# A change to a kernel

A Trainium2 kernel in raw Bass. Each change is traced through the code before it is run; then its result is given, and at the end why.

## The inputs

From the reference program:

~~~python
kernel_name = 'mk_recurrent_d1_jaxref_r8_9edaf7'
_drawn_inputs = setup_inputs
def setup_inputs(seed: int=0):
    np.random.seed(seed)
    _w = jnp.asarray
    def _L0_attn_setup():
        import jax, jax.numpy as jnp
        import numpy as np
        import math
        B, S, D = (1, 256, 512)
        H, KV, HD = (32, 8, 128)
        GROUPS = H // KV
        SYS_LEN, IMG_LEN = (35, 72)
        ENH, SUP = (1.5, 0.5)
        ROPE_BASE = 10000.0
        def _rope_cos_sin(seq_len, dtype):
            inv_freq = 1.0 / ROPE_BASE ** (jnp.arange(0, HD, 2, dtype=jnp.float32) / HD)
            pos = jnp.arange(seq_len, dtype=jnp.float32)
            freqs = pos[:, None] * inv_freq[None, :]
            emb = jnp.concatenate([freqs, freqs], axis=-1)
            return (jnp.cos(emb).astype(dtype), jnp.sin(emb).astype(dtype))
        def _rotate_half(x):
            x1, x2 = (x[..., :HD // 2], x[..., HD // 2:])
            return jnp.concatenate([-x2, x1], axis=-1)
        key = jax.random.key(seed)
        ks = jax.random.split(key, 5)
        scale = 0.02
        return {'hidden_states': jax.random.normal(ks[0], (B, S, D), dtype=jnp.float32), 'wq': jax.random.normal(ks[1], (H * HD, D), dtype=jnp.float32) * scale, 'wk': jax.random.normal(ks[2], (KV * HD, D), dtype=jnp.float32) * scale, 'wv': jax.random.normal(ks[3], (KV * HD, D), dtype=jnp.float32) * scale, 'wo': jax.random.normal(ks[4], (D, H * HD), dtype=jnp.float32) * scale}
    _L0_attn_in = _L0_attn_setup()
    def _L0_ffn_setup():
        import jax, jax.numpy as jnp
        import numpy as np
        LORA_SCALE = 16.0 / jnp.sqrt(16.0)
        TOP_K = 2
        key = jax.random.key(seed)
        k1, k2, k3, k4 = jax.random.split(key, 4)
        B_, S, D, O, E, R = (4, 256, 512, 512, 4, 16)
        x = jax.random.normal(k1, (B_, S, D), dtype=jnp.float32)
        router_w = jax.random.normal(k2, (E, D), dtype=jnp.float32) * 0.02
        A = jax.random.normal(k3, (E, R, D), dtype=jnp.float32) * 0.02
        B = jax.random.normal(k4, (O,), dtype=jnp.float32)
        B = jax.random.normal(k4, (E, O, R), dtype=jnp.float32) * 0.02
        return {'x': x, 'router_w': router_w, 'A': A, 'B': B}
    _L0_ffn_in = _L0_ffn_setup()
    _d = {'L0_attn_hidden_states': _L0_attn_in['hidden_states'], 'L0_attn_wq': _L0_attn_in['wq'], 'L0_attn_wk': _L0_attn_in['wk'], 'L0_attn_wv': _L0_attn_in['wv'], 'L0_attn_wo': _L0_attn_in['wo'], 'L0_ffn_router_w': _L0_ffn_in['router_w'], 'L0_ffn_A': _L0_ffn_in['A'], 'L0_ffn_B': _L0_ffn_in['B']}
    _x0 = _d['L0_attn_hidden_states']
    _d['L0_attn_hidden_states'] = jax.random.normal(jax.random.fold_in(jax.random.key(seed), 1), (8, 256, 512), dtype=_x0.dtype)
    del _x0
    return _d
def setup_inputs(seed=0):
    import zlib
    import numpy as np
    out = dict(_drawn_inputs(seed))
    spreads = {}
    factors = {'L0_attn_wq': 8.0,
     'L0_attn_wk': 8.0,
     'L0_attn_wv': 8.0,
     'L0_attn_wo': 8.0,
     'L0_ffn_router_w': 8.0,
     'L0_ffn_A': 8.0,
     'L0_ffn_B': 8.0}
    for name, (base, spread) in spreads.items():
        noise = np.random.default_rng([zlib.crc32(name.encode()), seed]).standard_normal(out[name].shape)
        drawn = base * np.exp(spread * noise) if base else spread * noise
        out[name] = jnp.asarray(drawn.astype(out[name].dtype))
    for name, factor in factors.items():
        out[name] = (out[name] * factor).astype(out[name].dtype)
    return out
~~~

## The kernel

This version passes the check below. Parts that the changes do not touch are left out, as marked.

~~~python
from contextlib import ExitStack
import numpy as np
import concourse.bass as bass
from concourse import mybir
F32 = mybir.dt.float32
F32R = mybir.dt.float32r
ALU = mybir.AluOpType
ACT = mybir.ActivationFunctionType
AX = mybir.AxisListType
P = 128
BATCHES, SEQ, DM = 8, 256, 512
HEADS, KV_HEADS, HD = 32, 8, 128
GROUP = HEADS // KV_HEADS
EXPERTS, RANK = 4, 16
# ... lines 15 to 18 left out
TOKENS = BATCHES * SEQ
TILES = TOKENS // P
BLOCK = 2 * SEQ
BLOCKS = TOKENS // BLOCK
BLOCK_TILES = BLOCK // P
# ... lines 24 to 28 left out
WK, WQ, WV, WO = 0, 1, 5, 6
CHUNKS = 10
AR = EXPERTS * RANK + EXPERTS
ER = EXPERTS * RANK
T_COSQ, T_SINQ, T_COSK, T_SINK, T_MASK, T_RATIO, T_IDENT = 0, 256, 512, 768, 1024, 1280, 1408
T_COLS = 1536
K, H0, H1, H2, H3 = range(5)
KINDS = ["k", "h0", "h1", "h2", "h3"]
BUF = {K: 0, H0: 1, H1: 1, H2: 0, H3: 1}
V = 5
WRITTEN = 8
FINAL = UNITS - BLOCKS
LAST = UNITS - 1
# ... lines 42 to 44 left out
def build(nc, x, w_seq, a_r, b_t, tables, out):
# ... lines 46 to 49 left out
    with ctx:
        def sb(name, shape, dt=F32, scope=ctx):
            return scope.enter_context(nc.sbuf_tensor(name, shape, dt))
        def pb(name, shape):
            return ctx.enter_context(nc.psum_tensor(name, shape, F32))
        def sem(name):
            return ctx.enter_context(nc.semaphore(name))
# ... lines 57 to 59 left out
        x_sb = sb("x_sb", [P, TILES, DM], F32, x_scope)
# ... lines 61 to 76 left out
        b_raw = sb("b_raw", [P, DM])
# ... lines 78 to 82 left out
        w_hi = sb("w_hi", [P, CHUNKS, 512], F32R)
# ... lines 84 to 88 left out
        v_hi = sb("v_hi", [P, BLOCK_TILES, HD], F32R)
        v_lo = sb("v_lo", [P, BLOCK_TILES, HD], F32R)
# ... lines 91 to 94 left out
        v_T = sb("v_T", [P, BLOCK])
        tab = sb("tab", [P, T_COLS])
        raw = sb("raw", [P, 2, 512])
        row_min = sb("row_min", [P, 2, 4])
        row_sum = sb("row_sum", [P, 4])
        row_inv = sb("row_inv", [P, 4])
        zero = sb("zero", [P, 1])
# ... lines 102 to 107 stand in the diff
        pT_hi = sb("pT_hi", [P, 2, ROWS], F32R)
        pT_lo = sb("pT_lo", [P, 2, ROWS], F32R)
        ident = tab[:, T_IDENT:T_IDENT + P]
        bank_a = pb("bank_a", [P, 512])
        bank_b = pb("bank_b", [P, 512])
        pair = [pb("pair0", [P, 2, 512]), pb("pair1", [P, 2, 512])]
        pv_ps = pb("pv_ps", [P, 512])
# ... lines 115 to 124 stand in the diff
        land_in = [sem(f"land_in{c}") for c in range(len(landing))]
        ar_in = sem("ar_in")
        b_in = sem("b_in")
        bhi_done = sem("bhi_done")
        blo_done = sem("blo_done")
        gmhi_done = sem("gmhi_done")
        stat_done = sem("stat_done")
        aggr_done = sem("aggr_done")
# ... lines 133 to 138 stand in the diff
        xlo_done = sem("xlo_done")
        arhi_done = sem("arhi_done")
        ar_done = sem("ar_done")
        gate_step = sem("gate_step")
# ... lines 143 to 150 left out
        whi_done = sem("whi_done")
        zero_done = sem("zero_done")
        w_ready = [sem(f"w_ready{c}") for c in range(CHUNKS)]
# ... lines 154 to 161 left out
        vT_done = sem("vT_done")
        vhi_done = sem("vhi_done")
        v_ready = sem("v_ready")
# ... lines 165 to 178 left out
        o_done = sem("o_done")
# ... lines 180 to 184 left out
        X_FIRST = 2 * BLOCK_TILES
# ... lines 186 to 196 left out
        for what, _ in steps[len(places):]:
# ... lines 198 to 210 left out
        def wait_side(eng, uses):
            if uses > SIDE_X:
                eng.wait_ge(side_out, uses - SIDE_X)
            elif uses:
                eng.wait_ge(xlo_done, X_FIRST + uses)
# ... lines 216 to 218 left out
        block = ctx.enter_context(nc.Block())
        def is_unit(u, n):
            return isinstance(u, int) and u == n
        def value(eng, v):
            return v if isinstance(v, int) else eng.snap(v)
        def slots(eng, u):
            return {c: value(eng, 4 * u + c) for c in range(-3, 8)}
        def units(eng, u):
            return [value(eng, u + c) if c else u for c in range(4)]
        @block.sync
# ... lines 229 to 240 stand in the diff
            def load_chunk(g, c):
                before = (c - 2) % CHUNKS
                sp.wait_ge(w_ready[before], value(sp, g + 1 if c >= 2 else g))
                sp.dma_start(raw[:, c % 2, :], w_seq[value(sp, g * CHUNKS + c), :, :]).then_inc(raw_in[c % 2], 16)
# ... lines 245 to 253 left out
            for r in range(2):
                sp.wait_ge(gate_out[r], 16 * TILES // 2)
            def load_xg(t, s):
                for dst, src in zip(xg[s], (x_t, g_dram)):
                    sp.dma_start(dst, src[t, :, :]).then_inc(xg_in[s], 16)
# ... lines 259 to 277 left out
            sp.wait_ge(out_done, 16 * TILES)
        @block.gpsimd
        def _(pool):
# ... lines 281 to 284 left out
            def inverse_std(b, t=None):
                s = slice(BLOCK_TILES * b, BLOCK_TILES * (b + 1)) if t is None else slice(t, t + 1)
                n = BLOCK_TILES if t is None else 1
                pool.wait_ge(vareps_done, BLOCK_TILES + b if t is None else t + 1)
                nc.gpsimd.tensor_tensor(rstd[:, s], meanvar[:, s, 1], minus_half[:, 0:n], ALU.pow).then_inc(rstd_done, 1)
            def split(g, c):
                r = c % 2
                pool.wait_ge(raw_in[r], value(pool, 16 * (CHUNKS // 2 * g + c // 2 - 2)))
                nc.gpsimd.tensor_tensor(w_hi[:, c, :], raw[:, r, :], zero[:, 0:1].to_broadcast([P, 512]),
                                        ALU.add).then_inc(whi_done, 1)
                pool.wait_ge(whi_done, value(pool, CHUNKS * g + c + 1))
# ... lines 296 to 307 stand in the diff
            def add_residual(t, s):
# ... lines 309 to 347 stand in the diff
                    if c2 is not None:
                        sin_product(H1, c2)
                        sin_product(H2, c2)
                    if g_next is None and i > 0:
# ... lines 352 to 355 left out
                    if i == 2 and g_next is not None:
                        pool.wait_ge(proj_done[H2], old)
                        split(g_next, WQ + 2)
                        pool.wait_ge(proj_done[H3], old)
# ... lines 360 to 362 left out
                    if i == 1 and g_next is not None:
                        pool.wait_ge(proj_done[K], old)
                        split(g_next, WK)
                        pool.wait_ge(proj_done[H0], old)
                        split(g_next, WQ)
                    if c3 is not None:
                        sin_product(K, c3)
                        sin_product(H0, c3)
                    if i == 2 and g_next is not None:
                        pool.wait_ge(proj_done[V], old)
                        split(g_next, WV)
                    if g_next is None:
# ... lines 375 to 380 stand in the diff
            add_residual(TILES - 3, 1)
        def three_pass(dst, w, x0):
            for c in range(DC):
                for n, (a, xs) in enumerate(((0, xT_hi), (0, xT_lo), (1, xT_hi))):
                    mm = nc.tensor.matmul(dst, w(a, c), xs[:, c, bass.ds(x0, BLOCK)], start=(c == 0 and n == 0),
                                          stop=(c == DC - 1 and n == 2))
            return mm
        def turn_x(t, bank):
            nc.tensor.wait_ge(norm_done, t + 1)
            for c in range(DC):
                mm = nc.tensor.transpose(bank[:, c * P:(c + 1) * P], x_sb[:, t, c * P:(c + 1) * P], ident)
            mm.then_inc(xpose_done, 1)
        def pe_side(u, j, p):
# ... lines 394 to 400 left out
            tiles = max(0, 4 * u - 1)
# ... lines 402 to 404 left out
            t0 = BLOCK_TILES * i
# ... lines 406 to 409 left out
            elif what == "ar":
# ... lines 411 to 413 left out
                three_pass(o_ps[0:AR, :], lambda w, c: (ar_hi, ar_lo)[w][:, c, :], BLOCK * i).then_inc(side_ps, 1)
            elif what == "mt":
                for t in range(BLOCK_TILES):
                    mm = nc.tensor.transpose(o_ps[:, AR * t:AR * (t + 1)], mid_T[:, t * P:(t + 1) * P],
                                             ident[0:AR, 0:AR])
                mm.then_inc(side_ps, 1)
            elif what == "gt":
# ... lines 421 to 423 left out
                for t in range(BLOCK_TILES):
                    mm = nc.tensor.transpose(o_ps[0:ER, t * P:(t + 1) * P], mid[:, t0 + t, 0:ER], ident)
                mm.then_inc(side_ps, 1)
            else:
                t = i % BLOCK_TILES
                nc.tensor.matmul(o_ps[:, :], gm_T[:, t * P:(t + 1) * P], b_hi[:, :], start=True, stop=False)
                nc.tensor.matmul(o_ps[:, :], gm_T[0:ER, t * P:(t + 1) * P], b_lo, start=False, stop=True)\
                    .then_inc(side_ps, 1)
        def project(kind, bank, chunk, x0, weights):
# ... lines 433 to 441 stand in the diff
            k0, k1 = slice(SEQ * b, SEQ * b + P), slice(SEQ * b, SEQ * b + SEQ)
            late = slice(SEQ * b + P, SEQ * b + SEQ)
            for h in range(2):
                head = 2 * hp + h
# ... lines 446 to 448 left out
                for n, (a, k) in enumerate(((q_hi, k_hi), (q_hi, k_lo), (q_lo, k_hi))):
                    mm = nc.tensor.matmul(ps[:, h, 2 * P:], a[:, head, late], k[:, k1], start=(n == 0), stop=(n == 2))
            mm.then_inc(scores_done, 1)
        def turn_probs(j):
            ps = pair[j % 2]
            for h in range(2):
                for s in range(ROWS // P):
                    mm = nc.tensor.transpose(ps[:, h, s * P:(s + 1) * P], probs[:, j % 2, h, s * P:(s + 1) * P], ident)
            mm.then_inc(pT_ps, 1)
        def prob_value(j):
# ... lines 459 to 462 left out
            for i, (dst, v, kb, p, c) in enumerate(parts):
                mm = nc.tensor.matmul(dst, v[:, 2 * b + kb, :], p[:, :, c:c + (P if kb else SEQ)], start=(i == 0), stop=(i == 5))
            mm.then_inc(pv_done, 1)
        def output_heads(b, t, bank, heads):
            rows = slice(SEQ * b + P * t, SEQ * b + P * (t + 1))
            for h in heads:
                for i, (a, w) in enumerate(((attn_hi, w_hi), (attn_hi, w_lo), (attn_lo, w_hi))):
                    mm = nc.tensor.matmul(bank, a[:, h, rows], w[:, WO + h, :], start=(h == 0 and i == 0),
                                          stop=(h == GROUP - 1 and i == 2))
            return mm
        def bank_free(kind, count):
            nc.tensor.wait_ge(cos_done[kind], count)
# ... lines 475 to 479 left out
        def output_tile(b, t, attn, before, weights=None, uses=0):
# ... lines 481 to 489 left out
        def pe_unit(u):
            pe = nc.tensor
            first, last, ahead = is_unit(u, 0), is_unit(u, LAST), not (is_unit(u, LAST) or is_unit(u, LAST - 1))
# ... lines 493 to 564 left out
            if not last:
                if ahead:
                    bank_free(K, c3)
                else:
                    pe.wait_ge(vT_done, c2)
                turn_v()
            if not last:
                bank_free(*((H0, c3) if ahead else (H3, c2)))
# ... lines 573 to 615 stand in the diff
            pe_unit(LAST - 1)
            pe_unit(LAST)
            n = 4 * UNITS
            for t in range(2):
                output_heads(1, t, pair[0][:, t, :], range(0, 2))
            pe.wait_ge(attn_ready, n)
            for t in range(2):
                output_heads(1, t, pair[0][:, t, :], range(2, GROUP)).then_inc(o_done, 1)
        def x_high(t, bank):
            nc.scalar.wait_ge(xpose_done, t + 1)
            nc.scalar.activation(xT_hi[:, :, t * P:(t + 1) * P], bank.rearrange("p (c t) -> p c t", c=DC),
                                 ACT.Copy).then_inc(xhi_done, 1)
# ... lines 628 to 630 left out
        def act_side(u, j, p):
# ... lines 632 to 660 left out
        def swap_halves(kind, bank, count, before, before_count):
            act = nc.scalar
            act.wait_ge(proj_done[kind], count)
            if before is not None:
                act.wait_ge(sum_done[before], before_count)
            r = rot[:, BUF[kind], :]
            half = HD // 2
            nc.scalar.activation(r[0:half, :], bank[half:HD, :], ACT.Copy)
            nc.scalar.activation(r[half:HD, :], bank[0:half, :], ACT.Copy).then_inc(rot_done[kind], 1)
        def q_high(kind, count, used):
            act = nc.scalar
            act.wait_ge(sum_done[kind], count)
            if used is not None:
                act.wait_ge(scores_done, used)
            nc.scalar.activation(q_hi[:, kind - H0, :], cosx[:, BUF[kind], :], ACT.Copy).then_inc(qhi_done[kind], 1)
        def k_high(count, used):
            act = nc.scalar
            act.wait_ge(sum_done[K], count)
# ... lines 679 to 696 stand in the diff
            nc.scalar.activation(probs[:, j % 2, :, 0:P], pair[j % 2][:, :, P:2 * P], ACT.Copy).then_inc(hilo_done, 1)
        def exponents(j, done):
            act = nc.scalar
            act.wait_ge(masked_done, done)
            for h in range(2):
                for qt in range(2):
                    s = probs[:, j % 2, h, P * qt:P * qt + P * (qt + 1)]
                    i = 2 * h + qt
                    a = nc.scalar.activation(s, s, ACT.Exp, bias=row_min[:, j % 2, i:i + 1], scale=-1.0,
                                             accum_out=row_sum[:, i:i + 1])
            a.then_inc(exp_done, 1)
        def normalise_rows(j, done):
            act = nc.scalar
            act.wait_ge(inv_done, done)
            for h in range(2):
                for qt in range(2):
                    s = probs[:, j % 2, h, P * qt:P * qt + P * (qt + 1)]
                    i = 2 * h + qt
                    a = nc.scalar.activation(s, s, ACT.Copy, scale=row_inv[:, i:i + 1])
            a.then_inc(probs_ready, 1)
        def rows_high(j, done, before):
            act = nc.scalar
            act.wait_ge(pT_ps, done)
            if before is not None:
                act.wait_ge(pv_done, before)
            nc.scalar.activation(pT_hi[:, :, :], pair[j % 2][:, :, 0:ROWS], ACT.Copy).then_inc(pThi_done, 1)
        def attn_high(j, done, old):
            act = nc.scalar
            act.wait_ge(pv_done, done)
            if old is not None:
                act.wait_ge(o_done, old)
            nc.scalar.activation(attn_hi[:, 2 * (j % 2):2 * (j % 2) + 2, SEQ * (j // 2):SEQ * (j // 2 + 1)],
                                 pv_ps[:, :].rearrange("p (h q) -> p h q", h=2), ACT.Copy).then_inc(attnhi_done, 1)
        def act_unit(u):
            first, last, ahead = is_unit(u, 0), is_unit(u, LAST), not (is_unit(u, LAST) or is_unit(u, LAST - 1))
# ... lines 732 to 779 left out
            if not last:
                exponents(0, n4[5])
                low_scores(1, n4[6])
                normalise_rows(0, n4[5])
            attn_high(3, n4[4], None if first else n4[0])
# ... lines 785 to 825 stand in the diff
            low_scores(1, 2)
# ... lines 827 to 833 stand in the diff
            act_unit(LAST)
        def statistics(tiles, count):
            dve = nc.vector
            for t in tiles:
                ins = nc.vector.bn_stats(stats[:, t % BLOCK_TILES, :], x_sb[:, t, :])
            ins.then_inc(stat_done, 1)
            dve.wait_ge(stat_done, count)
            for t in tiles:
                ins = nc.vector.bn_aggr(meanvar[:, t, :], stats[:, t % BLOCK_TILES, :])
            ins.then_inc(aggr_done, 1)
# ... lines 844 to 859 stand in the diff
            nc.vector.tensor_tensor(xT_lo[:, :, s], bank.rearrange("p (c t) -> p c t", c=DC),
                                    xT_hi[:, :, s].bitcast(F32), ALU.subtract).then_inc(xlo_done, 1)
        def split_ar():
# ... lines 863 to 872 left out
        def dve_side(u, j, p):
# ... lines 874 to 902 left out
        def route_choose():
# ... lines 904 to 925 left out
            tt(gate[:, :, :], logits, wide(gmax[:, :]), ALU.subtract).then_inc(gate_shift, 1)
        def route_weigh():
# ... lines 928 to 934 left out
            for e in range(EXPERTS):
                m = mid[:, :, RANK * e:RANK * (e + 1)]
                ins = tt(m, m, gate[:, :, e].unsqueeze(2).to_broadcast([P, TILES, RANK]), ALU.mult)
            ins.then_inc(gm_done, 1)
        def cos_product(kind, bank, count, old=None, old_count=None):
# ... lines 940 to 945 stand in the diff
                                    tab[:, s:s + SEQ].unsqueeze(1).to_broadcast([P, 2, SEQ]),
                                    ALU.mult).then_inc(cos_done[kind], 1)
        def rotate(kind, count):
            nc.vector.wait_ge(sin_done[kind], count)
            nc.vector.wait_ge(cos_done[kind], count)
            dst = k_full[:, :] if kind == K else cosx[:, BUF[kind], :]
            nc.vector.tensor_tensor(dst, cosx[:, BUF[kind], :], rot[:, BUF[kind], :], ALU.add)\
                .then_inc(sum_done[kind], 1)
        def q_low(kind, count):
            nc.vector.wait_ge(qhi_done[kind], count)
            h = kind - H0
            nc.vector.tensor_tensor(q_lo[:, h, :], cosx[:, BUF[kind], :], q_hi[:, h, :].bitcast(F32), ALU.subtract)\
                .then_inc(q_ready[kind], 1)
# ... lines 959 to 967 stand in the diff
            s = (slice(None), slice(2 * (j % 2), 2 * (j % 2) + 2), slice(SEQ * (j // 2), SEQ * (j // 2 + 1)))
            nc.vector.tensor_tensor(attn_lo[s], pv_ps[:, :].rearrange("p (h q) -> p h q", h=2),
                                    attn_hi[s].bitcast(F32), ALU.subtract).then_inc(attn_ready, 1)
        def rows_low(j, done):
            nc.vector.wait_ge(pThi_done, done)
            nc.vector.tensor_tensor(pT_lo[:, :, :], pair[j % 2][:, :, 0:ROWS], pT_hi[:, :, :].bitcast(F32),
                                    ALU.subtract).then_inc(pT_ready, 1)
        def mask_rows(j, done):
# ... lines 976 to 995 left out
        def row_inverse(done):
            nc.vector.wait_ge(exp_done, done)
            nc.vector.reciprocal(row_inv[:, :], row_sum[:, :]).then_inc(inv_done, 1)
        def add_tile(tile, done, start=False, final=None, bank=None, xg_set=None, tail=False):
# ... lines 1000 to 1009 left out
            dve.wait_ge(xg_in[xg_set], value(dve, 32 * (final // 2 + 1)) if xg_set < 2 else 32)
            nc.vector.tensor_tensor(y, y, xg[xg_set][1], ALU.mult).then_inc(y_gated, 1)
# ... lines 1012 to 1015 left out
        def dve_unit(u):
            first, last, ahead = is_unit(u, 0), is_unit(u, LAST), not (is_unit(u, LAST) or is_unit(u, LAST - 1))
# ... lines 1018 to 1020 left out
            def tile_in(b, t):
                k = 2 * b + t
                back = 4 if b else 0
                final = 4 * (u - FINAL) + k - back if closing and not (u == FINAL and b) else None
                add_tile(value(nc.vector, (4 * u + k - back + TILES) % TILES), value(nc.vector, 4 * u + k + 1 - back),
                         start=isinstance(u, int) and u - b < BLOCKS, final=final, bank=(o_ps, bank_b)[t][:, :], xg_set=t)
# ... lines 1027 to 1041 stand in the diff
            row_inverse(n4[3])
            if not last:
# ... lines 1044 to 1051 stand in the diff
                cos_product(H2, bank_b, c2)
            dve_side(u, 1, 2)
            if not last:
                q_low(H1, c2)
# ... lines 1056 to 1089 left out
            attn_low(3, n4[4])
            tile_in(0, 1)
            if ahead:
                rotate(H0, c3)
# ... lines 1094 to 1142 stand in the diff
                dve_unit(u)
            n = 4 * UNITS
            for i in range(2):
                t = TILES - 2 + i
                add_tile(t, n - 1 + i, final=t, bank=pair[0][:, i, :], xg_set=2 * i, tail=True)
def kernel(**inputs):
# ... lines 1149 to 1154 left out
    w_seq = np.ascontiguousarray(np.concatenate(
# ... lines 1156 to 1160 left out
    b_t = np.ascontiguousarray(np.asarray(inputs["L0_ffn_B"]).transpose(0, 2, 1).reshape(EXPERTS * RANK, DM))
# ... lines 1162 to 1171 left out
    tables = np.concatenate([cos, sin, cos * fold, sin * fold, mask, ratio, np.eye(P)], axis=1).astype(f32)
# ... lines 1173 to 1180 left out
~~~

## The check

Each version is built for the chip and then run in the instruction-level simulator with its race detector on. The run must end, and the outputs must be finite and agree with the reference within bounds. A version can fail by a data race, a semaphore race, a deadlock, NaN or inf, wrong values, a read of memory that it has not written, or a refusal by the build. The simulator fills memory that was never written with NaN and refuses most reads of bytes that still belong to an earlier tile.

## Change 1, to the kernel above

~~~diff
--- before.py
+++ after.py
@@ -102,6 +102,7 @@
         stats = sb("stats", [P, BLOCK_TILES, 6])
         meanvar = sb("meanvar", [P, TILES, 2])
         rstd = sb("rstd", [P, TILES])
+        shift = sb("shift", [P, TILES])
         minus_half = sb("minus_half", [P, BLOCK_TILES])
         attn_hi = sb("attn_hi", [P, GROUP, BLOCK], F32R)
         attn_lo = sb("attn_lo", [P, GROUP, BLOCK], F32R)
@@ -115,10 +116,13 @@
         o_ps = pb("o_ps", [P, 512])
         probs_flat = probs[:, :, :, :].rearrange("p i h k -> p (i h k)")
         landing = [raw[:, 0, :], raw[:, 1, :], v_T[:, :]] + [probs_flat[:, 512 * i:512 * (i + 1)] for i in range(3)]
-        first_banks = [pair[0][:, 0, :], pair[0][:, 1, :], pair[1][:, 0, :], pair[1][:, 1, :],
-                       pair[1][:, 0, :], pair[1][:, 1, :], pv_ps[:, :], o_ps[:, :]]
+        first_banks = [pair[0][:, 0, :], pair[0][:, 1, :], pair[1][:, 0, :], pair[1][:, 1, :]] + \
+                      [pair[0][:, 0, :], pair[0][:, 1, :]] * 2
+        FIRST_V, FIRST_H3 = pair[1][:, 0, :], pair[1][:, 1, :]
+        FIRST = (WK, WQ, WQ + 1, WQ + 2, WV, WQ + 3)
         mid_flat = mid[:, :, :].rearrange("p t r -> p (t r)")
         xg = [(mid_flat[:, 0:DM], mid_flat[:, DM:2 * DM]), (raw[:, 0, :], raw[:, 1, :]), (rot[:, 0, :], cosx[:, 0, :])]
+        ident_in = sem("ident_in")
         tables_in = sem("tables_in")
         x_in = [sem(f"x_in{b}") for b in range(BLOCKS)]
         x0_in = [sem(f"x0_in{t}") for t in range(BLOCK_TILES)]
@@ -133,6 +137,7 @@
         vareps_done = sem("vareps_done")
         half_done = sem("half_done")
         rstd_done = sem("rstd_done")
+        shift_done = sem("shift_done")
         norm_done = sem("norm_done")
         xpose_done = sem("xpose_done")
         xhi_done = sem("xhi_done")
@@ -229,12 +234,17 @@
         def _(sp):
             for t in range(BLOCK_TILES):
                 sp.dma_start(x_sb[:, t, :], x_t[t, :, :]).then_inc(x0_in[t], 16)
-            for c in range(len(landing)):
+            for c in range(WQ + 1):
+                sp.dma_start(landing[c], w_seq[c, :, :]).then_inc(land_in[c], 16)
+            sp.dma_start(tab[:, 0:T_IDENT], tables[:, 0:T_IDENT]).then_inc(tables_in, 16)
+            for c in range(WQ + 1, len(landing)):
                 sp.dma_start(landing[c], w_seq[c, :, :]).then_inc(land_in[c], 16)
             for b in range(1, BLOCKS):
                 sp.dma_start(x_sb[:, BLOCK_TILES * b:BLOCK_TILES * (b + 1), :],
                              x_t[BLOCK_TILES * b:BLOCK_TILES * (b + 1), :, :].rearrange("t p d -> p t d"))\
                   .then_inc(x_in[b], 16)
+            for half in range(2):
+                sp.dma_start(b_raw[ER * half:ER * (half + 1), :], b_t).then_inc(b_in, 16)
             for c in range(WO, WO + 2):
                 sp.wait_ge(w_ready[c - WO], 1)
                 sp.dma_start(raw[:, c % 2, :], w_seq[c, :, :]).then_inc(raw_in[c % 2], 16)
@@ -296,12 +306,14 @@
                 nc.gpsimd.tensor_tensor(w_lo[:, c, :], raw[:, r, :], w_hi[:, c, :].bitcast(F32),
                                         ALU.subtract).then_inc(w_ready[c], 1)
             def first_low(c):
-                pool.wait_ge(whi_done, c + 1)
+                pool.wait_ge(whi_done, FIRST.index(c) + 1)
                 nc.gpsimd.tensor_tensor(w_lo[:, c, :], landing[c], w_hi[:, c, :].bitcast(F32), ALU.subtract)\
                     .then_inc(w_ready[c], 1)
             def sin_product(kind, count):
                 s = T_SINK if kind == K else T_SINQ
                 v = rot[:, BUF[kind], :].rearrange("p (b t) -> p b t", b=2)
+                if is_unit(count, 1):
+                    pool.wait_ge(tables_in, 16)
                 pool.wait_ge(rot_done[kind], count)
                 nc.gpsimd.tensor_tensor(v, v, tab[:, s:s + SEQ].unsqueeze(1).to_broadcast([P, 2, SEQ]),
                                         ALU.mult).then_inc(sin_done[kind], 1)
@@ -309,39 +321,19 @@
                 y = y_sum[:, t, :]
                 pool.wait_ge(y_gated, t + 1)
                 nc.gpsimd.tensor_tensor(y, y, xg[s][0], ALU.add).then_inc(y_final, 1)
-            for t in range(BLOCK_TILES):
-                inverse_std(0, t)
-            for c in range(WQ + 2):
-                first_low(c)
-            inverse_std(1)
-            first_low(WQ + 2)
-            pool.wait_ge(tables_in, 16)
-            sin_product(K, 1)
-            first_low(WV)
-            sin_product(H0, 1)
-            first_low(WQ + 3)
-            sin_product(H1, 1)
-            sin_product(H2, 1)
-            sin_product(H3, 1)
-            sin_product(H0, 2)
-            inverse_std(2)
-            sin_product(K, 2)
             def group(g, g_next):
-                first = is_unit(g, 0)
+                first = 1 if is_unit(g, 0) else 0
                 u0 = value(pool, 4 * g)
                 old = None if g_next is None else value(pool, u0 + 4)
-                for i in range(BLOCKS):
+                for i in range(first, BLOCKS):
                     c2 = None if g_next is None and i == 3 else value(pool, u0 + i + 2)
                     c3 = None if g_next is None and i >= 2 else value(pool, u0 + i + 3)
                     if g_next is None and i > 0:
                         add_residual(4 * i - 2, 0)
                     if i == 0:
-                        if not first:
-                            pool.wait_ge(o_done, value(pool, 4 * u0))
+                        pool.wait_ge(o_done, value(pool, 4 * u0))
                         split(g, WO)
                         split(g, WO + 1)
-                        if first:
-                            inverse_std(3)
                     if i == 2 and g_next is not None:
                         pool.wait_ge(proj_done[H1], old)
                         split(g_next, WQ + 1)
@@ -375,6 +367,37 @@
                         add_residual(4 * i, 0)
                         if i < 3:
                             add_residual(4 * i + 1, 1)
+            def pool_opening():
+                inverse_std(0, 0)
+                inverse_std(0, 1)
+                inverse_std(0, 2)
+                first_low(WK)
+                inverse_std(0, 3)
+                first_low(WQ)
+                first_low(WQ + 1)
+                inverse_std(1)
+                sin_product(K, 1)
+                first_low(WQ + 2)
+                sin_product(H0, 1)
+                first_low(WV)
+                inverse_std(2)
+                first_low(WQ + 3)
+                sin_product(H1, 1)
+                sin_product(H2, 1)
+                sin_product(H3, 1)
+                inverse_std(3)
+                sin_product(H0, 2)
+                sin_product(K, 2)
+                split(0, WO)
+                split(0, WO + 1)
+                sin_product(H1, 2)
+                sin_product(H2, 2)
+                split(0, WO + 2)
+                split(0, WO + 3)
+                sin_product(H3, 2)
+                sin_product(K, 3)
+                sin_product(H0, 3)
+            pool_opening()
             group(0, 1)
             loop(pool, 1, KV_HEADS - 1, lambda g: group(g, pool.snap(g + 1)))
             group(KV_HEADS - 1, None)
@@ -433,9 +456,9 @@
             nc.tensor.wait_ge(w_ready[chunk], weights)
             three_pass(bank[:, :], lambda w, c: (w_hi, w_lo)[w][:, chunk, c * P:(c + 1) * P], x0)\
                 .then_inc(proj_done[kind], 1)
-        def turn_v():
+        def turn_v(bank=bank_a):
             for t in range(BLOCK_TILES):
-                mm = nc.tensor.transpose(bank_a[:, t * P:(t + 1) * P], v_T[:, t * P:(t + 1) * P], ident)
+                mm = nc.tensor.transpose(bank[:, t * P:(t + 1) * P], v_T[:, t * P:(t + 1) * P], ident)
             mm.then_inc(vt_ps, 1)
         def scores(j):
             b, hp, ps = j // 2, j % 2, pair[j % 2]
@@ -573,43 +596,43 @@
             output_tile(0, 1, n4[2], n4[0] if last else None)
         @block.tensor
         def _(pe):
-            pe.wait_ge(tables_in, 16)
-            def keep_clock(columns, times):
+            pe.wait_ge(ident_in, 16)
+            def keep_clock(times):
                 for _ in range(times):
-                    nc.tensor.matmul(o_ps[:, 0:columns], ident, tab[:, 0:columns], start=True, stop=True)
-            keep_clock(512, 2)
+                    nc.tensor.matmul(o_ps[:, 0:P], ident, ident, start=True, stop=True)
+            keep_clock(8)
             for t in range(BLOCK_TILES):
                 turn_x(t, first_banks[t])
-                keep_clock(P, 2)
-            keep_clock(512, 1)
+                keep_clock(2)
+            keep_clock(4)
             pe.wait_ge(xlo_done, BLOCK_TILES)
             project(K, bank_a, WK, 0, 1)
             project(H0, bank_b, WQ, 0, 1)
             project(H1, pv_ps, WQ + 1, 0, 1)
             project(H2, o_ps, WQ + 2, 0, 1)
-            bank_free(K, 1)
-            project(V, bank_a, WV, 0, 1)
             turn_x(4, first_banks[4])
             turn_x(5, first_banks[5])
-            bank_free(H0, 1)
-            project(H3, bank_b, WQ + 3, 0, 1)
+            project(V, FIRST_V, WV, 0, 1)
+            pe.wait_ge(xlo_done, 5)
+            turn_x(6, first_banks[6])
+            pe.wait_ge(xlo_done, 6)
+            turn_x(7, first_banks[7])
+            project(H3, FIRST_H3, WQ + 3, 0, 1)
+            pe.wait_ge(vT_done, 1)
+            bank_free(H1, 1)
+            turn_v(pv_ps)
+            pe.wait_ge(xlo_done, X_FIRST)
             for kind in (K, H0, H1):
                 pe.wait_ge(q_ready[kind], 1)
             scores(0)
-            bank_free(H1, 1)
-            turn_x(6, first_banks[6])
-            bank_free(H2, 1)
-            turn_x(7, first_banks[7])
-            pe.wait_ge(vT_done, 1)
-            turn_v()
-            pe.wait_ge(xlo_done, X_FIRST)
+            bank_free(H0, 1)
+            project(H0, bank_b, WQ, BLOCK, 1)
+            bank_free(K, 1)
+            project(K, bank_a, WK, BLOCK, 1)
             bank_free(H3, 1)
-            project(H0, bank_b, WQ, BLOCK, 1)
             for kind in (H2, H3):
                 pe.wait_ge(q_ready[kind], 1)
             scores(1)
-            pe.wait_ge(v_ready, 1)
-            project(K, bank_a, WK, BLOCK, 1)
             for u in range(WRITTEN):
                 pe_unit(u)
             loop(pe, WRITTEN, LAST - 1, pe_unit)
@@ -679,18 +702,18 @@
             if used is not None:
                 act.wait_ge(scores_done, used)
             nc.scalar.activation(k_hi, k_full[:, :], ACT.Copy).then_inc(qhi_done[K], 1)
-        def copy_vT(count, before_count):
+        def copy_vT(count, before_count, bank=bank_a):
             act = nc.scalar
             act.wait_ge(proj_done[V], count)
             if before_count is not None:
                 act.wait_ge(vt_ps, before_count)
-            nc.scalar.activation(v_T[:, :], bank_a[:, :], ACT.Copy).then_inc(vT_done, 1)
-        def v_high(count, used):
+            nc.scalar.activation(v_T[:, :], bank[:, :], ACT.Copy).then_inc(vT_done, 1)
+        def v_high(count, used, bank=bank_a):
             act = nc.scalar
             act.wait_ge(vt_ps, count)
             if used is not None:
                 act.wait_ge(pv_done, used)
-            nc.scalar.activation(v_hi[:, :, :], bank_a[:, :].rearrange("p (k d) -> p k d", k=BLOCK_TILES),
+            nc.scalar.activation(v_hi[:, :, :], bank[:, :].rearrange("p (k d) -> p k d", k=BLOCK_TILES),
                                  ACT.Copy).then_inc(vhi_done, 1)
         def low_scores(j, done):
             nc.scalar.wait_ge(scores_done, done)
@@ -785,41 +808,51 @@
             if not last:
                 v_high(c2, n4[4])
                 exponents(1, n4[6])
-        @block.scalar
-        def _(act):
-            nc.scalar.dma_start(tab[:, :], tables).then_inc(tables_in, 16)
-            for half in range(2):
-                nc.scalar.dma_start(b_raw[ER * half:ER * (half + 1), :], b_t).then_inc(b_in, 16)
-            def first_high(c):
-                nc.scalar.wait_ge(land_in[c], 16)
-                nc.scalar.activation(w_hi[:, c, :], landing[c], ACT.Copy).then_inc(whi_done, 1)
-            for t in range(BLOCK_TILES - 1):
-                x_high(t, first_banks[t])
+        def x_shifted(t0, t1, count):
+            nc.scalar.wait_ge(shift_done, count)
+            for t in range(t0, t1):
+                nc.scalar.activation(x_sb[:, t, :], x_sb[:, t, :], ACT.Identity, bias=shift[:, t:t + 1],
+                                     scale=rstd[:, t:t + 1]).then_inc(norm_done, 1)
+        def first_high(c):
+            nc.scalar.wait_ge(land_in[c], 16)
+            nc.scalar.activation(w_hi[:, c, :], landing[c], ACT.Copy).then_inc(whi_done, 1)
+        def weights_split():
+            for c in (WQ + 2, WQ + 3, WV):
+                nc.scalar.wait_ge(w_ready[c], 1)
+        def act_opening():
+            x_shifted(0, 1, 1)
+            x_shifted(1, 2, 2)
+            x_high(0, first_banks[0])
             first_high(WK)
-            x_high(BLOCK_TILES - 1, first_banks[BLOCK_TILES - 1])
-            for c in range(WQ, WQ + 3):
-                first_high(c)
+            x_shifted(2, 3, 3)
+            x_high(1, first_banks[1])
+            x_shifted(3, 4, 4)
+            x_high(2, first_banks[2])
+            first_high(WQ)
+            x_high(3, first_banks[3])
+            first_high(WQ + 1)
+            first_high(WQ + 2)
             swap_halves(K, bank_a, 1, None, None)
             first_high(WV)
+            x_shifted(4, 8, 5)
             swap_halves(H0, bank_b, 1, None, None)
+            x_shifted(8, 12, 6)
             first_high(WQ + 3)
             k_high(1, None)
             swap_halves(H1, pv_ps, 1, H0, 1)
             q_high(H0, 1, None)
+            x_high(4, first_banks[4])
+            x_high(5, first_banks[5])
+            copy_vT(1, None, FIRST_V)
             swap_halves(H2, o_ps, 1, K, 1)
             q_high(H1, 1, None)
-            copy_vT(1, None)
-            x_high(4, first_banks[4])
-            x_high(5, first_banks[5])
-            swap_halves(H3, bank_b, 1, H1, 1)
-            act.wait_ge(w_ready[WQ + 2], 1)
-            act.wait_ge(w_ready[WQ + 3], 1)
-            act.wait_ge(w_ready[WV], 1)
+            x_high(6, first_banks[6])
+            x_high(7, first_banks[7])
+            swap_halves(H3, FIRST_H3, 1, H1, 1)
+            weights_split()
             low_scores(0, 1)
             q_high(H2, 1, None)
-            x_high(6, first_banks[6])
-            x_high(7, first_banks[7])
-            v_high(1, None)
+            v_high(1, None, pv_ps)
             q_high(H3, 1, None)
             exponents(0, 1)
             swap_halves(H0, bank_b, 2, H3, 1)
@@ -827,7 +860,50 @@
             normalise_rows(0, 1)
             swap_halves(K, bank_a, 2, H2, 1)
             exponents(1, 2)
-            for u in range(WRITTEN):
+            x_shifted(12, 16, 7)
+            rows_high(0, 1, None)
+            normalise_rows(1, 2)
+            low_scores(2, 3)
+            q_high(H0, 2, 3)
+            rows_high(1, 2, 1)
+            attn_high(0, 1, None)
+            exponents(2, 3)
+            act_side(0, 1, 0)
+            swap_halves(H1, bank_a, 2, H0, 2)
+            low_scores(3, 4)
+            act_side(0, 1, 1)
+            k_high(2, 4)
+            normalise_rows(2, 3)
+            attn_high(1, 2, None)
+            swap_halves(H2, bank_b, 2, K, 2)
+            act_side(0, 1, 2)
+            q_high(H1, 2, 3)
+            act_side(0, 1, 3)
+            rows_high(2, 3, 2)
+            exponents(3, 4)
+            act_side(0, 2, 0)
+            swap_halves(H3, bank_b, 2, H1, 2)
+            copy_vT(2, 1)
+            low_scores(0, 5)
+            act_side(0, 2, 1)
+            normalise_rows(3, 4)
+            q_high(H2, 2, 4)
+            attn_high(2, 3, None)
+            swap_halves(K, bank_a, 3, H2, 2)
+            q_high(H3, 2, 4)
+            swap_halves(H0, bank_b, 3, H3, 2)
+            rows_high(3, 4, 3)
+            exponents(0, 5)
+            low_scores(1, 6)
+            normalise_rows(0, 5)
+            attn_high(3, 4, None)
+            v_high(2, 4)
+            exponents(1, 6)
+        @block.scalar
+        def _(act):
+            nc.scalar.dma_start(ident, tables[:, T_IDENT:T_COLS]).then_inc(ident_in, 16)
+            act_opening()
+            for u in range(1, WRITTEN):
                 act_unit(u)
             loop(act, WRITTEN, LAST - 1, act_unit)
             act_unit(LAST - 1)
@@ -844,16 +920,16 @@
             dve.wait_ge(aggr_done, count)
             s = slice(tiles[0], tiles[-1] + 1)
             nc.vector.tensor_scalar(meanvar[:, s, 1], meanvar[:, s, 1], EPS, None, ALU.add).then_inc(vareps_done, 1)
-        def normalise(tiles, count):
+        def shifts(t0, t1, count):
             nc.vector.wait_ge(rstd_done, count)
-            for t in tiles:
-                nc.vector.tensor_scalar(x_sb[:, t, :], x_sb[:, t, :], meanvar[:, t, 0:1], rstd[:, t:t + 1],
-                                        ALU.subtract, ALU.mult).then_inc(norm_done, 1)
+            nc.vector.scalar_tensor_tensor(out=shift[:, t0:t1], in0=meanvar[:, t0:t1, 0], scalar=-1.0,
+                                           in1=rstd[:, t0:t1], op0=ALU.mult, op1=ALU.mult).then_inc(shift_done, 1)
+        def first_statistics(t):
+            nc.vector.wait_ge(x0_in[t], 16)
+            statistics([t], t + 1)
         def block_statistics(b):
             nc.vector.wait_ge(x_in[b], 16)
             statistics(range(BLOCK_TILES * b, BLOCK_TILES * (b + 1)), BLOCK_TILES + b)
-        def block_normalise(b):
-            normalise(range(BLOCK_TILES * b, BLOCK_TILES * (b + 1)), BLOCK_TILES + b)
         def x_low(t, bank):
             s = slice(t * P, (t + 1) * P)
             nc.vector.wait_ge(xhi_done, t + 1)
@@ -940,6 +1016,8 @@
             s = T_COSK if kind == K else T_COSQ
             if old is not None:
                 nc.vector.wait_ge(q_ready[old], old_count)
+            if is_unit(count, 1):
+                nc.vector.wait_ge(tables_in, 16)
             nc.vector.wait_ge(rot_done[kind], count)
             nc.vector.tensor_tensor(cosx[:, BUF[kind], :].rearrange("p (b t) -> p b t", b=2),
                                     bank[:, :].rearrange("p (b t) -> p b t", b=2),
@@ -959,9 +1037,9 @@
         def k_low(count):
             nc.vector.wait_ge(qhi_done[K], count)
             nc.vector.tensor_tensor(k_lo, k_full[:, :], k_hi.bitcast(F32), ALU.subtract).then_inc(q_ready[K], 1)
-        def v_low(count):
+        def v_low(count, bank=bank_a):
             nc.vector.wait_ge(vhi_done, count)
-            nc.vector.tensor_tensor(v_lo[:, :, :], bank_a[:, :].rearrange("p (k d) -> p k d", k=BLOCK_TILES),
+            nc.vector.tensor_tensor(v_lo[:, :, :], bank[:, :].rearrange("p (k d) -> p k d", k=BLOCK_TILES),
                                     v_hi[:, :, :].bitcast(F32), ALU.subtract).then_inc(v_ready, 1)
         def attn_low(j, done):
             nc.vector.wait_ge(attnhi_done, done)
@@ -1027,15 +1105,11 @@
             rows_low(0, n4[1])
             if not first:
                 tile_in(1, 0)
-            if first:
-                block_statistics(3)
             mask_rows(2, n4[3])
             if not last:
                 q_low(H0, c2)
             if not first:
                 tile_in(1, 1)
-            if first:
-                block_normalise(2)
             rows_low(1, n4[2])
             attn_low(0, n4[1])
             dve_side(u, 1, 0)
@@ -1044,8 +1118,6 @@
                 cos_product(H1, bank_a, c2, H0, c2)
             mask_rows(3, n4[4])
             dve_side(u, 1, 1)
-            if first:
-                block_normalise(3)
             if not last:
                 rotate(H1, c2)
                 k_low(c2)
@@ -1094,49 +1166,97 @@
             if not last:
                 v_low(c2)
                 row_inverse(n4[6])
-        @block.vector
-        def _(dve):
-            for t in range(BLOCK_TILES):
-                dve.wait_ge(x0_in[t], 16)
-                statistics([t], t + 1)
-                if t > 0:
-                    normalise([t - 1], t)
-            normalise([BLOCK_TILES - 1], BLOCK_TILES)
-            for t in range(BLOCK_TILES):
-                x_low(t, first_banks[t])
+        def dve_opening():
+            first_statistics(0)
+            first_statistics(1)
+            shifts(0, 1, 1)
+            first_statistics(2)
+            shifts(1, 2, 2)
+            x_low(0, first_banks[0])
+            first_statistics(3)
+            shifts(2, 3, 3)
+            x_low(1, first_banks[1])
+            shifts(3, 4, 4)
+            x_low(2, first_banks[2])
+            x_low(3, first_banks[3])
             block_statistics(1)
-            dve.wait_ge(tables_in, 16)
+            shifts(4, 8, 5)
             cos_product(K, bank_a, 1)
-            block_normalise(1)
-            cos_product(H0, bank_b, 1)
             rotate(K, 1)
             k_low(1)
+            cos_product(H0, bank_b, 1)
             rotate(H0, 1)
+            block_statistics(2)
+            cos_product(H1, pv_ps, 1, H0, 1)
             q_low(H0, 1)
-            cos_product(H1, pv_ps, 1, H0, 1)
+            shifts(8, 12, 6)
+            x_low(4, first_banks[4])
+            x_low(5, first_banks[5])
             cos_product(H2, o_ps, 1)
             rotate(H1, 1)
             q_low(H1, 1)
             rotate(H2, 1)
-            x_low(4, first_banks[4])
-            x_low(5, first_banks[5])
-            cos_product(H3, bank_b, 1, H1, 1)
+            x_low(6, first_banks[6])
+            x_low(7, first_banks[7])
+            cos_product(H3, FIRST_H3, 1, H1, 1)
             mask_rows(0, 1)
             q_low(H2, 1)
-            x_low(6, first_banks[6])
-            x_low(7, first_banks[7])
             rotate(H3, 1)
-            v_low(1)
+            v_low(1, pv_ps)
             q_low(H3, 1)
             row_inverse(1)
             cos_product(H0, bank_b, 2, H3, 1)
             mask_rows(1, 2)
             rotate(H0, 2)
-            block_statistics(2)
             cos_product(K, bank_a, 2, H2, 1)
             rotate(K, 2)
             row_inverse(2)
-            for u in range(WRITTEN):
+            block_statistics(3)
+            shifts(12, 16, 7)
+            rows_low(0, 1)
+            mask_rows(2, 3)
+            q_low(H0, 2)
+            rows_low(1, 2)
+            attn_low(0, 1)
+            dve_side(0, 1, 0)
+            row_inverse(3)
+            cos_product(H1, bank_a, 2, H0, 2)
+            mask_rows(3, 4)
+            dve_side(0, 1, 1)
+            rotate(H1, 2)
+            k_low(2)
+            cos_product(H2, bank_b, 2)
+            dve_side(0, 1, 2)
+            q_low(H1, 2)
+            dve_side(0, 1, 3)
+            rows_low(2, 3)
+            attn_low(1, 2)
+            rotate(H2, 2)
+            row_inverse(4)
+            dve_side(0, 2, 0)
+            cos_product(H3, bank_b, 2, H1, 2)
+            mask_rows(0, 5)
+            dve_side(0, 2, 1)
+            rotate(H3, 2)
+            q_low(H2, 2)
+            q_low(H3, 2)
+            cos_product(K, bank_a, 3, H2, 2)
+            rows_low(3, 4)
+            attn_low(2, 3)
+            add_tile(0, 1, start=True, bank=o_ps[:, :])
+            cos_product(H0, bank_b, 3, H3, 2)
+            row_inverse(5)
+            mask_rows(1, 6)
+            rotate(K, 3)
+            attn_low(3, 4)
+            add_tile(1, 2, start=True, bank=bank_b[:, :])
+            rotate(H0, 3)
+            v_low(2)
+            row_inverse(6)
+        @block.vector
+        def _(dve):
+            dve_opening()
+            for u in range(1, WRITTEN):
                 dve_unit(u)
             loop(dve, WRITTEN, FINAL, dve_unit)
             for u in range(FINAL, UNITS):
~~~

### Trace

1. Hunks in order.
- New SBUF `shift` [P,16].
- `first_banks` has 8 entries: pair0/pair1 banks for tiles 0-3, then pair0's two banks twice. `FIRST_V`, `FIRST_H3` are pair1's banks, and `FIRST` lists the chunk order. Semaphores `ident_in`, `shift_done` are new.
- SP loads `tab[:, 0:T_IDENT]` (tables_in) after three chunks, and loads `b_raw` (b_in) after the x blocks.
- Pool: `first_low` counts through `FIRST.index`; `sin_product` waits for tables at count 1; the opening is rewritten; group 0 starts at i = 1.
- PE: `ident_in` gate, `turn_v(bank)`, new opening order.
- ACT: `copy_vT`/`v_high` take a bank; `x_shifted` normalises; opening and unit 0 are written out.
- DVE: `shifts` replaces `normalise`; `cos_product` waits for tables at count 1; `v_low` takes a bank; opening and unit 0 are written out.

2. `shift` and the ACT normalisation. `shifts` is a `scalar_tensor_tensor` over SBUF fp32 with an immediate -1.0: shift = -mean·rstd. ACT then computes scale·x + bias = rstd·x - mean·rstd, which is the form the Trainium skill's "ScalarE: Activation LUTs" gives, with [P,1] pointer operands. The values match the old subtract-then-multiply up to rounding. Growth is 64 bytes per partition.

3. Counts on that chain. Pool's rstd_done goes 1, 2, 3, 4 for tiles, then 5, 6, 7 for blocks 1, 2, 3. `shifts` waits 1 to 7 in the same order, and `x_shifted` waits shift_done 1 to 7. `inverse_std(0, t)` waits vareps_done t+1; block b waits 4+b. DVE makes one vareps increment per `statistics` call: 4, then 5, 6, 7. norm_done rises 1 to 16 on ACT alone. `x_shifted` reads rstd after shift_done, itself after DVE's wait on rstd_done, so that read is ordered.

4. Does `first_low` now match ACT's order? ACT issues WK, WQ, WQ+1, WQ+2, WV, WQ+3; `FIRST` is (0, 1, 2, 3, 5, 4). `first_low(WV)` waits whi_done 5 and `first_low(WQ+3)` waits 6. Both equal the place of their `first_high`. `split(0, WO)` then waits for 7, its own increment.

5. Tables. Could any reader precede the load? PE reads only `ident` in `keep_clock` and `turn_x`, after `ident_in`. Pool's first table read is `sin_product(K, 1)` with the tables_in wait, and DVE's is `cos_product(K, bank_a, 1)` with the same wait; `mask_rows` follows it on DVE. Consumers of `b_in` are in left-out lines.

6. PSUM in PE's opening. `turn_x(4)` and `turn_x(5)` overwrite the banks of tiles 0 and 1 after `pe.wait_ge(xlo_done, BLOCK_TILES)`. V and H3 take the banks of tiles 2 and 3, covered by the same wait. `turn_x(6)` has xlo_done 5 and `turn_x(7)` has 6. `turn_v(pv_ps)` has `bank_free(H1, 1)`, that is cos_done[H1] ≥ 1; the cosine product itself waits for rot_done[H1], so ACT's reads are over too. No overwrite is open here.

7. `copy_vT(1, None, FIRST_V)` writes v_T, the landing place of chunk WQ+1. It waits proj_done[V]; PE projected H1 earlier, behind w_ready[WQ+1] ≥ 1, so Pool's read of the landing bytes is finished. Probs landings are covered by `weights_split()` before `low_scores(0, 1)`.

8. Now DVE's opening, line by line.
- `cos_product(K, bank_a, 1)`: rot_done[K] comes from `swap_halves(K, bank_a, 1, None, None)`. It goes through.
- `rotate(K, 1)`: needs sin_done[K] and cos_done[K]. Pool reaches `sin_product(K, 1)` after `inverse_std(1)`, whose vareps 5 was issued by DVE earlier.
- `k_low(1)`: needs qhi_done[K] from ACT's `k_high(1, None)`. Before it ACT has `x_shifted(4, 8, 5)` (shift_done 5, already issued on DVE), `swap_halves(H0, ...)`, then `x_shifted(8, 12, 6)`.

9. That last wait is shift_done ≥ 6. Who supplies it? `shifts(8, 12, 6)` stands on DVE after `k_low(1)`, after `rotate(H0, 1)`, `block_statistics(2)`, `cos_product(H1, ...)` and `q_low(H0, 1)`. ACT's `k_high(1, None)` stands after `x_shifted(8, 12, 6)`. So `k_low(1)` waits for qhi_done[K] = 1, `k_high` sits behind shift_done 6, and shift_done 6 sits behind `k_low(1)`. The wait is `nc.vector.wait_ge(qhi_done[K], count)`; the only increment of qhi_done[K] printed is in `k_high`. This is a cycle of two queues: DVE holds at `k_low(1)`, ACT at `x_shifted(8, 12, 6)`.

10. A second place, independent of ACT: `cos_product(H1, pv_ps, 1, H0, 1)` is followed by `q_low(H0, 1)`. With old = H0, `cos_product` executes `nc.vector.wait_ge(q_ready[old], old_count)`, so DVE waits for q_ready[H0] ≥ 1. The printed increment is `.then_inc(q_ready[kind], 1)` in `q_low`, the next call on the same engine. The version before had `q_low(H0, 1)` ahead of that product. The semaphore is 0 there, so DVE would block on its own later instruction.

11. Could either be escaped by overlap? A wait on a queue holds what stands behind it, and the Trainium skill's "PSUM — Partial Sum Buffer" states that ScalarE and VectorE queues are strict FIFO. The later `q_low` or `shifts` cannot overtake. The q_ready wait also protects cosx[1], shared through `BUF` by H0 and H1, so it is a real wait and not conditional on the unit.

12. Remaining places, briefly. Pool's first trip is replaced by written calls: `split(0, WO)` waits raw_in[0] ≥ 16·(0+3-2) = 16, and WO+1 likewise on raw_in[1]; SP loads both after w_ready[0] and w_ready[1]. For WO+2 the wait is 32, after w_ready[6]. The dropped `inverse_std(3)` reappears before `sin_product(H0, 2)`. These would hold, but Pool stops much earlier, at `inverse_std(2)`, whose vareps 6 comes after `k_low(1)` on DVE.

13. Weighing. Every access up to the stopping point has its wait, and no new operand looks illegal. The stall of step 9 is met first and that of step 10 lies just behind it; both are certain on every schedule. The forecast is a deadlock in the opening, before any output is written.

Verdict before the run: it deadlocks (chance of passing: 2 in 100).

### Result

The version deadlocked.

~~~text
DeadlockException: Deadlock detected!
simulate(): machine quiescent with 14 timeline(s) still parked — deadlock:
  Core 0: DVE waits for ACT, ACT waits for DVE.
  The program has branches, so an instruction said to be still to come may never run.
  Core 0: DVE is stuck at I-5307 (TensorTensor, kernel.py:1039): qhi_done_k (Sem183) is 0 and must be >= 1. ACT I-3861 (Activation, kernel.py:704) would add 1, but comes 5 instructions after I-3854, where ACT is stuck; 10 more instructions would add to it.
  Core 0: ACT is stuck a
~~~

## Trying a fix

Step 9: DVE sits in `k_low(1)`, qhi_done_k 0 against 1; ACT's cut line fits `x_shifted(8, 12, 6)`. Step 10 is the second knot. Step 12 misses a third: `inverse_std(3)` precedes sines that `rotate(H0, 2)` needs before `block_statistics(3)`. Reordering supplies each producer.

~~~diff
--- before.py
+++ after.py
@@ -386,7 +386,7 @@
                 sin_product(H2, 1)
                 sin_product(H3, 1)
-                inverse_std(3)
                 sin_product(H0, 2)
                 sin_product(K, 2)
+                inverse_std(3)
                 split(0, WO)
                 split(0, WO + 1)
@@ -837,9 +837,9 @@
             x_shifted(4, 8, 5)
             swap_halves(H0, bank_b, 1, None, None)
-            x_shifted(8, 12, 6)
             first_high(WQ + 3)
             k_high(1, None)
             swap_halves(H1, pv_ps, 1, H0, 1)
             q_high(H0, 1, None)
+            x_shifted(8, 12, 6)
             x_high(4, first_banks[4])
             x_high(5, first_banks[5])
@@ -1188,6 +1188,6 @@
             rotate(H0, 1)
             block_statistics(2)
+            q_low(H0, 1)
             cos_product(H1, pv_ps, 1, H0, 1)
-            q_low(H0, 1)
             shifts(8, 12, 6)
             x_low(4, first_banks[4])
~~~

ACT now issues `k_high` and `q_high(H0)` before waiting for shift_done 6, DVE makes q_ready[H0] before needing it, and Pool gives both second sines before waiting for vareps_done 7. All counts and their order stay. The remaining risk is PE's dropped `v_ready` wait: `prob_value(0)` overwrites `pv_ps` and reads `v_lo`, and only a left-out line of `pe_unit` can guard that. A pass is more likely than not. Chance of passing: 72 in 100.

The patched version passed the check.

The patched version passed the check; it was not run on a chip. The patch cures the fault by order alone, adds no wait and keeps the change, though no hunk was tested alone. ACT's shift of tiles 8 to 11 now queues behind `q_high(H0, 1, None)`. The forecast's "only a left-out line of `pe_unit` can guard that" is too narrow: PE's printed wait for q_ready[H3] ≥ 1 before `scores(1)` guards it too, since DVE issues `v_low(1, pv_ps)` ahead of `q_low(H3, 1)`. The forecast on that risk rested on left-out lines; the pass shows no fault there under the check, but not which line guards it.

## Why change 1 failed

The deciding rule comes from the waits in the code and from the Trainium skill's "PSUM — Partial Sum Buffer": ScalarE and VectorE queues are strict FIFO, so an increment behind a blocked wait cannot come until that wait is met; in a cycle it is never met. Before the change DVE normalised x itself, so ACT had no shift_done wait ahead of `k_high`. `q_low(H0, 1)` preceded the H1 product, and Pool's `inverse_std(3)` followed `sin_product(K, 2)`. A chip would hang too (not run).

The trace in hindsight. Step 9 decided it. The message confirms the pair of engines and DVE's wait; ACT's own line is cut, but `k_high` standing 5 instructions after the stuck one fits `x_shifted(8, 12, 6)`. Step 10's second cycle is real by the code, but no run reached it; the patched version puts `q_low(H0, 1)` first.

Step 1 miscounts: it has SP load `tab[:, 0:T_IDENT]` "after three chunks", but `range(WQ + 1)` with WQ = 1 gives two, WK and WQ. The slip does not touch the verdict.

Step 12 is false in one claim. It says that the calls it lists, `inverse_std(3)` before `sin_product(H0, 2)` among them, "would hold". `inverse_std(3)` waits for vareps_done 7, from `block_statistics(3)`, which DVE reaches only after `rotate(H0, 2)`; that needs sin_done[H0] 2 from the Pool call behind `inverse_std(3)`. This third cycle is also read from the code, not shown by a run, and the patched version lacks it.

Step 5 left the consumers of `b_in` open in left-out lines. The failing run stopped too early to settle them; the patched version's pass shows no fault there under the check.

To carry over. When hand-ordering several engines' opening queues, take each moved call, find the increment that its wait needs, and check that the increment does not itself stand behind the call on the same queue, and that nothing ahead of it on its own queue waits, directly or through other queues, for the moved call or something behind it. Continue past the first cycle, including calls moved on the Pool queue.
